# A change to a kernel

A Trainium2 kernel in raw Bass. Each change is traced through the code before it is run; then its result is given, and at the end why.

## The inputs

From the reference program:

~~~python
kernel_name = 'mk_prb_d1_jaxref_r4_2d4126'
~~~

The reference program's inputs, by name, type and shape:

~~~text
L0_attn_x: float32 [8, 512, 256]
L0_attn_W_q: float32 [256, 256]
L0_attn_b_q: float32 [256]
L0_attn_W_k: float32 [256, 256]
L0_attn_b_k: float32 [256]
L0_attn_W_v: float32 [256, 256]
L0_attn_b_v: float32 [256]
L0_attn_W_o: float32 [256, 256]
L0_attn_b_o: float32 [256]
L0_attn_rel_k_table: float32 [5, 16]
L0_attn_rel_v_table: float32 [5, 16]
L0_ffn_W_r: float32 [256, 256]
L0_ffn_W_k: float32 [256, 256]
L0_ffn_W_v: float32 [256, 256]
L0_ffn_mu_r: float32 [256]
L0_ffn_mu_k: float32 [256]
~~~

## The kernel

This version passes the check below. Parts that the changes do not touch are left out, as marked.

~~~python
from contextlib import ExitStack
import numpy as np
import concourse.bass as bass
from concourse import mybir
F32 = mybir.dt.float32
F16 = mybir.dt.float16
F32R = mybir.dt.float32r
I32 = mybir.dt.int32
ALU = mybir.AluOpType
ACT = mybir.ActivationFunctionType
P = 128
HEADS, HD = 16, 16
CH = 2
GROUP = 4
STEPS = 8
SLOTS = 8
LEAD = 3
SCALE = 0.25
M_UNIT = 64.0
TWO_UNITS = float(np.full(2, M_UNIT, np.float16).view(np.float32)[0])
MASKED = -1e30
HIGH_BITS = -4096
EPS = 1e-5
ROOT_GUESS = 0x5F3759DF
NEWTON = 3
KEY_AT = [768, 0, 512, 384]
HEAD_COLS = 1280
FILLS = [
    [(0, 0, 0)],
    [(0, 1, 0), (0, 3, 384)],
    [(1, 0, 0)],
    [(1, 1, 0), (1, 3, 384)],
    [(0, 2, 0), (1, 2, 256)],
]
FILL_SLOT = {0: 0, 1: 1, 3: 2, 4: 3, 6: 4}
MAX_BANK = [n % 3 for n in range(STEPS * SLOTS - 1)] + [1]
JOBS = [
    ("xf", 0, 1, 0, 0, [0]),
    ("xf", 1, 1, 1, 1, [3]),
    ("heads", 2, -1, 0, 0, [4]),
    ("ffn_v", 1, 0, 0, 1, [5, 6, 7, 8]),
    ("q", 0, 1, 0, 0, [9, 9, 10, 10, 11, 11]),
    ("m", 1, 0, 0, 1, [11]),
    ("k", 0, 1, 0, 1, [13, 13, 14, 14, 15, 15]),
    ("q", 1, 1, 1, 0, [16, 16, 17, 17, 19, 19]),
    ("heads", 3, -1, 1, 1, [20]),
    ("k", 1, 1, 1, 0, [21, 21, 22, 22, 23, 23]),
    ("m", 2, 0, 1, 1, [25]),
    ("v", 0, 1, 0, 1, [28, 29, 30, 30]),
    ("pairs", 0, 1, 0, 0, [29]),
    ("band", 0, 1, 0, 0, [31]),
    ("yT", 0, -1, 0, 0, [33]),
    ("yT", 1, -1, 1, 1, [35]),
    ("heads", 0, 0, 2, 1, [37]),
    ("o", 0, -1, 0, 0, [37, 38, 39, 39]),
    ("o", 1, -1, 1, 1, [40, 41, 42, 43]),
    ("m", 3, 0, 2, 0, [41]),
    ("v", 1, 1, 1, 0, [43, 44, 45, 45]),
    ("ffn_k", 0, 1, 0, 1, [46, 46, 46, 47, 47, 47]),
# ... lines 60 to 66 left out
BANK_OF = {(what, which): bank for what, which, _, _, bank, _ in JOBS}
class Batch:
    def __init__(self, offset, register=None):
        self.offset, self.register = offset, register
    def __add__(self, n):
        return Batch(self.offset + n, self.register)
    def __sub__(self, n):
        return self + -n
    @property
    def parity(self):
        return self.offset % 2
    def real(self, batches):
        return self.register is not None or 0 <= self.offset < batches
    def is_first(self, offset):
        return self.register is None and self.offset == offset
    def index(self):
        return self.offset if self.register is None else self.register * 2 + self.offset
class Count:
    def __init__(self, sem, n, first, unit=1):
        self.sem, self.n, self.first, self.unit = sem, n, first, unit
    def after(self, it, pos):
        fixed = (self.n * (it.offset - self.first[0]) + pos - self.first[1] + 1) * self.unit
        if it.register is None:
            return self.sem, max(fixed, 0)
        assert fixed > 0, "an event before the first, in the loop"
        return self.sem, it.register * (2 * self.n * self.unit) + fixed
    def happened(self, it, pos):
        return it.register is not None or (it.offset, pos) >= self.first
def rwkv_attention_block(nc, x, W_q, b_q, W_k, b_k, W_v, b_v, W_o, b_o, rel_k, rel_v, W_r, W_fk, W_fv,
                         mu_r, mu_k, out):
    BATCHES, SEQ, E = x.shape
    TB = SEQ // P
    NG = HEADS // GROUP
# ... lines 100 to 102 left out
    with ExitStack() as ctx:
        def sb(name, shape, dt=F32):
            return ctx.enter_context(nc.sbuf_tensor(name, shape, dt))
        def sem(name):
            return ctx.enter_context(nc.semaphore(name))
# ... lines 108 to 119 left out
        key_mask = sb("key_mask", [P, SEQ])
        x_nat = [sb(f"x_nat{i}", [P, TB, E]) for i in range(2)]
        w_sum = [sb(f"w_sum{i}", [P, TB, E]) for i in range(2)]
        stats = sb("stats", [P, TB, 6])
        mean_var = sb("mean_var", [P, TB, 2])
        rstd, var_eps, root_a, root_b, neg_mean = (sb(n, [P, TB]) for n in ("rstd", "var_eps", "root_a", "root_b", "neg_mean"))
        turns = sb("turns", [P, TB * E])
        xn = turns[:, :].rearrange("p (t n) -> p t n", n=E)
        pair_rows = turns[:, 0:SEQ]
        yT = turns[:, :].rearrange("p (c n) -> p c n", n=SEQ)
        xf = sb("xf", [P, CH, SEQ + 1])
        dx = sb("dx", [P, CH, SEQ])
        xr = sb("xr", [P, CH, SEQ])
        xk = dx
        x_high, x_low = (sb(n, [P, CH, SEQ], F32R) for n in ("x_high", "x_low"))
        cut = sb("cut", [P, SEQ])
# ... lines 136 to 157 left out
        mT = sb("mT", [HEADS, P], F16)
        band_arg = [sb(f"band_arg{g}", [P, 2, GROUP, TB]) for g in range(NG)]
        band_exp = [sb(f"band_exp{g}", [P, 2, GROUP, TB]) for g in range(NG)]
        band_sum = sb("band_sum", [P, GROUP, TB])
        band_a = sb("band_a", [P, TB, GROUP, HD])
        band_b = sb("band_b", [P, TB, GROUP, HD])
        band_v = sb("band_v", [P, TB, GROUP, HD])
        oT = sb("oT", [P, SEQ])
        denom = sb("denom", [P, TB, GROUP])
        inv = sb("inv", [P, TB, GROUP])
        num = sb("num", [P, TB, GROUP, HD])
        y = sb("y", [P, TB, E])
        split_q = [nc.dram_tensor(f"split_q{c}", (2 * P, SEQ), F16, kind="Internal").ap() for c in range(CH)]
        split_k = [nc.dram_tensor(f"split_k{c}", (2 * P, SEQ), F16, kind="Internal").ap() for c in range(CH)]
        bank = [ctx.enter_context(nc.psum_tensor(f"bank{i}", [P, 512], F32)) for i in range(8)]
        max_bank, fill_bank, o_bank, spare = bank[0:3], bank[3:5], bank[5], bank[6:8]
        weights_in = [sem(f"w_{n}_in") for n in ("q", "k", "v", "o", "ffn")]
        rows_in = sem("rows_in")
        consts_ready, vconsts_ready, turned_weights, cols_made = (
            sem(n) for n in ("consts_ready", "vconsts_ready", "turned_weights", "cols_made"))
        weights_taken, cols_taken, rows_ready, zeros_ready, w_halved = (
            sem(n) for n in ("weights_taken", "cols_taken", "rows_ready", "zeros_ready", "w_halved"))
        pool_waited, dve_waited, sp_waited = sem("pool_waited"), sem("dve_waited"), sem("sp_waited")
        def count(name, n, first, unit=1):
            return Count(sem(name), n, first, unit)
        x_loaded = count("x_loaded", 1, (-2, 0), 16)
        ln_step = count("ln_step", 2, (-2, 0))
        centred = count("centred", TB, (-2, 0))
        root_step = count("root_step", 3 * NEWTON + 3, (-2, 0))
        xn_made = count("xn_made", 1, (-2, 0))
        xn_turned = count("xn_turned", 2, (-1, 0))
        xf_stored = count("xf_stored", 2, (-1, 0))
        q_made = count("q_made", 2, (-1, 0))
        q_taken = count("q_taken", 2, (-1, 0))
        q_low = count("q_low", 2, (-1, 0))
        k_made = count("k_made", 2, (-1, 0))
        k_high = count("k_high", 2, (-1, 0))
        k_low = count("k_low", 2, (-1, 0))
        k_taken = count("k_taken", 2, (-1, 0))
        split_stored = [count(f"split_stored{c}", 4, (-1, 0), 16) for c in range(CH)]
        stack_loaded = [count(f"stack_loaded{g}", 6, (0 if g == 3 else -1, 0), 16) for g in range(NG)]
        pairs_summed = count("pairs_summed", 1, (-1, 0))
        pairs_taken = count("pairs_taken", 1, (-1, 0))
        band_turned = count("band_turned", 1, (-1, 0))
        band_taken = count("band_taken", 1, (-1, 0))
        v_made = count("v_made", 2, (-1, 0))
        v_taken = count("v_taken", 2, (-1, 0))
        v_own_made = count("v_own_made", 2, (-1, 0))
        v_shifted = count("v_shifted", 3, (-1, 0), 16)
        dx_made = count("dx_made", 2, (-1, 0))
        x_halved = count("x_halved", 2, (-1, 0))
        x_high_made = count("x_high_made", 2, (-1, 0))
        xk_high_made = count("xk_high_made", 2, (-1, 0))
        x_rested = count("x_rested", 2, (-1, 0))
        xk_halved = count("xk_halved", 2, (-1, 0))
# ... lines 213 to 230 left out
        m_copied = count("m_copied", 4, (-1, 3))
        m_row = [count(f"m_row{g}", 1, (-1 if g == 0 else 0, 0), 16) for g in range(NG)]
        scored = count("scored", 40, (0, 0))
        probs_made = count("probs_made", 40, (0, 0))
# ... lines 235 to 250 left out
        def spare_free(job, it):
            n, at, bank = job - 1, it, JOBS[job][4]
            while True:
                if n < 0:
                    n, at = n + len(JOBS), at - 1
                what, _, ahead, pos, b, _ = JOBS[n]
                if b == bank and (at.offset < -1 or (at + ahead).real(BATCHES)):
                    return last_read[what].after(at, pos)
                n -= 1
        def iterations(eng, body):
            for b in (-2, -1, 0):
                body(Batch(b))
            with eng.Fori(0, 3) as i:
                body(Batch(1, i))
                body(Batch(2, i))
            for b in (7, 8):
                body(Batch(b))
        def has_ln(it):
            return it.register is not None or it.offset <= 6
        def max_target(it, s):
            return (it, s + LEAD) if s + LEAD < STEPS else (it + 1, s + LEAD - STEPS)
        def max_back(n):
            back = 1
            while MAX_BANK[n - back] != MAX_BANK[n]:
                back += 1
            return back
        SETTLE = {1: (0, 1), 3: (0, 2), 5: (0, 3), 7: (1, 0)}
        TAIL = {0: (-1, 2), 2: (-1, 3), 4: (0, 0), 6: (0, 1)}
        TAKE = (5, 21, 38, 51)
        BAND = {1: (-1, 3), 3: (0, 0), 5: (0, 1), 7: (0, 2)}
# ... lines 281 to 283 left out
        def _(sp):
            def load_weights():
                for n, (src, dst) in enumerate(((W_q, w_whole[0]), (W_k, w_whole[1]), (W_v, w_v), (W_o, w_o))):
                    sp.dma_start(dst[:, :, :], src.rearrange("(c p) n -> p c n", p=P)).then_inc(weights_in[n], 16)
                for n, src in enumerate((W_r, W_fk, W_fv)):
                    sp.dma_start(probs[0][:, n, 0:CH * E].rearrange("p (c n) -> p c n", c=CH),
                                 src.rearrange("(c p) n -> p c n", p=P)).then_inc(weights_in[4], 16)
# ... lines 291 to 306 left out
            def store_split(it, c):
                for n, (src, dst, half, ready) in enumerate((
                        (qh, split_q, 0, q_taken), (ql, split_q, 1, q_low),
                        (kh, split_k, 0, k_high), (kl, split_k, 1, k_low))):
                    if n == 0 and (it.register is not None or it.offset >= 0):
                        for g in (2 * c, 2 * c + 1):
                            sp.wait_ge(*stack_loaded[g].after(it if g == 3 else it - 1, 5))
                            sp.sem_inc(sp_waited, 1)
                    sp.wait_ge(*ready.after(it, c))
                    sp.dma_start(dst[c].rearrange("(h l e) t -> h l e t", l=2, e=HD)[:, half, :, :],
                                 src[:, c, :]).then_inc(split_stored[c].sem, 16)
            def body(it):
# ... lines 319 to 321 left out
                if has_ln(it):
                    if it.register is not None or it.offset > -2:
                        sp.wait_ge(*ln_step.after(late, 0))
                        sp.sem_inc(sp_waited, 1)
                    if it.register is not None or it.offset >= 0:
# ... lines 327 to 329 left out
                    sp.dma_start(x_nat[it.parity][:, :, :], x_rows[bass.ds(where, 1)].rearrange("o p t e -> p (o t) e")
                                 if it.register is not None else x_rows[where]).then_inc(x_loaded.sem, 16)
                if it.is_first(-2):
                    load_weights()
# ... lines 334 to 340 left out
                if late.real(BATCHES):
                    for j in range(2):
                        sp.wait_ge(*summed.after(it, j))
                        at = late.index()
                        dst = (out_rows[bass.ds(at, 1)].rearrange("o p t e -> p (o t) e")
                               if it.register is not None else out_rows[at])
                        sp.dma_start(dst[:, 2 * j:2 * j + 2, :], w_sum[late.parity][:, 2 * j:2 * j + 2, :]).then_inc(out_stored[j].sem, 16)
                if nxt.real(BATCHES):
                    sp.wait_ge(*v_taken.after(it, 1))
# ... lines 350 to 360 left out
        def _(pool):
# ... lines 362 to 386 left out
            def split_q_low(it, c):
                pool.wait_ge(*q_taken.after(it, c))
                pool.wait_ge(*split_stored[c].after(it - 1, 3))
                nc.gpsimd.tensor_tensor(ql[:, c, :], qf[:, c, :], qh[:, c, :], ALU.subtract).then_inc(q_low.sem, 1)
            def split_k_low(it, c):
                pool.wait_ge(*k_high.after(it, c))
                pool.wait_ge(*split_stored[c].after(it - 1, 3))
                nc.gpsimd.tensor_tensor(kl[:, c, :], kf[:, c, :], kh[:, c, :], ALU.subtract).then_inc(k_low.sem, 1)
            def body(it):
                nxt = it + 1
                for s in range(STEPS):
                    if s == 0 and nxt.real(BATCHES):
                        for c in range(CH):
                            pool.wait_ge(*x_high_made.after(it, c))
                            nc.gpsimd.tensor_tensor(x_low[:, c, :], xf[:, c, 1:SEQ + 1], x_high[:, c, :].bitcast(F32),
                                                    ALU.subtract).then_inc(x_rested.sem, 1)
                        for c in range(CH):
                            pool.wait_ge(*xf_stored.after(it, c))
                            if c == 0:
                                pool.wait_ge(*ffn_k_made.after(it - 1, 1))
                            nc.gpsimd.tensor_tensor(dx[:, c, :], xf[:, c, 0:SEQ], xf[:, c, 1:SEQ + 1],
                                                    ALU.subtract).then_inc(dx_made.sem, 1)
                    if s == 1 and it.real(BATCHES):
                        pool.wait_ge(*ffn_v_taken.after(it, 0))
# ... lines 411 to 440 left out
                    if s == 4 and nxt.real(BATCHES):
                        for c in range(CH):
                            pool.wait_ge(*xk_high_made.after(it, c))
                            nc.gpsimd.tensor_tensor(x_low[:, c, :], xk[:, c, :], x_high[:, c, :].bitcast(F32),
                                                    ALU.subtract).then_inc(xk_rested.sem, 1)
                    if s in BAND and (it + BAND[s][0]).real(BATCHES):
                        at, g = it + BAND[s][0], BAND[s][1]
# ... lines 448 to 460 left out
                        nc.gpsimd.tensor_tensor(band_a[:, :, :, :], own, e_own.unsqueeze(3).to_broadcast(wide),
                                                ALU.mult).then_inc(band_step.sem, 1)
                        nc.gpsimd.tensor_tensor(band_b[:, :, :, :], prev, e_prev.unsqueeze(3).to_broadcast(wide),
                                                ALU.mult).then_inc(band_step.sem, 1)
                        pool.wait_ge(*band_step.after(at, 3 * pos + 2))
                        nc.gpsimd.tensor_tensor(band_v[:, :, :, :], band_a[:, :, :, :], band_b[:, :, :, :],
# ... lines 467 to 482 left out
        def _(act):
# ... lines 484 to 491 left out
            def take_weights():
                for n, dst in enumerate((w_rT, w_whole[2], w_fvT)):
                    act.wait_ge(turned_weights, n + 1)
                    nc.scalar.activation(dst[:, :, :], bank[3 + n][:, :].rearrange("p (c n) -> p c n", c=CH),
                                         ACT.Copy, scale=0.5 if dst is w_fvT else 1.0).then_inc(weights_taken, 1)
            def take_cols():
                act.wait_ge(cols_made, 1)
                nc.scalar.activation(cols[:, :, :], o_bank[:, 0:12].rearrange("p (a c) -> p a c", c=CH),
                                     ACT.Copy).then_inc(cols_taken, 1)
                act.wait_ge(cols_taken, 1)
            def take_gate(it, j):
                act.wait_ge(*gate_made.after(it, j))
                act.wait_ge(*ffn_added.after(it if j else it - 1, 1 - j))
                nc.scalar.activation(gate[:, 2 * j:2 * j + 2, :],
                                     spare[BANK_OF["gate", j]][:, :].rearrange("p (t n) -> p t n", t=2),
                                     ACT.Tanh, scale=0.5).then_inc(gate_taken.sem, 1)
            def body(it):
                nxt, late = it + 1, it - 1
                for s in range(STEPS):
                    for k in range(SLOTS):
                        n = SLOTS * s + k
                        if k == 0 and s in TAIL and (it + TAIL[s][0]).real(BATCHES):
# ... lines 514 to 516 left out
                            nc.scalar.activation(oT[:, :], o_bank[:, :], ACT.Copy).then_inc(o_taken.sem, 1)
                        if n == 5 and it.is_first(-1):
                            take_cols()
                        if n == 8 and it.is_first(-1):
                            take_weights()
                        if n in (1, 4) and nxt.real(BATCHES):
# ... lines 523 to 528 left out
                        if n in (3, 6, 35, 37) and nxt.real(BATCHES):
                            c = int(n in (6, 37))
                            halved, done = (x_halved, x_high_made) if n < 8 else (xk_halved, xk_high_made)
                            act.wait_ge(*halved.after(it, c))
                            act.wait_ge(*(ffn_k_made.after(late, 1) if n < 8 else k_made.after(it, 1)))
                            nc.scalar.activation(x_high[:, c, :], cut[:, :],
                                                 ACT.Copy).then_inc(done.sem, 1)
                        if s in SETTLE and n == {1: 12, 3: 26, 5: 42, 7: 59}[s] and (it + SETTLE[s][0]).real(BATCHES):
                            at, g = it + SETTLE[s][0], SETTLE[s][1]
                            act.wait_ge(*m_turned.after(at, g - 1))
                            before = (at, g - 1) if g else (at - 1, 3)
                            act.wait_ge(*m_row[before[1]].after(before[0] - (before[1] == 0), 0))
                            nc.scalar.activation(mT[:, :], spare[BANK_OF["m", g]][0:HEADS, 0:P // 2].bitcast(F16),
# ... lines 542 to 566 left out
                            nc.scalar.activation(pair_rows[:, :], spare[BANK_OF["pairs", 0]][:, :],
                                                 ACT.Copy).then_inc(pairs_taken.sem, 1)
                        if n == 32 and nxt.real(BATCHES):
                            act.wait_ge(*band_turned.after(it, 0))
                            nc.scalar.activation(band[nxt.parity][:, :, :, :].rearrange("p t a (c h) -> p (t a c) h", h=8),
                                                 spare[BANK_OF["band", 0]][:, :].rearrange("p (g w) -> p g w", w=32)[:, :, 0:8],
                                                 ACT.Copy).then_inc(band_taken.sem, 1)
                        if s in SETTLE and (it + SETTLE[s][0]).real(BATCHES):
                            at, g = it + SETTLE[s][0], SETTLE[s][1]
                            if k == 3:
                                act.wait_ge(*band_shifted.after(at, g - 1))
                                act.wait_ge(*band_values.after(at - 1, g + 1))
                                nc.scalar.activation(band_exp[g][:, :, :, :], band_arg[g][:, :, :, :], ACT.Exp,
                                                     scale=SCALE).then_inc(band_exped.sem, 1)
                        if n in (34, 36) and late.real(BATCHES):
                            c = (n - 34) // 2
                            act.wait_ge(*y_turned.after(it, c))
                            if nxt.real(BATCHES):
                                act.wait_ge(*band_taken.after(it, 0))
                            nc.scalar.activation(yT[:, c, :], spare[BANK_OF["yT", c]][:, :],
                                                 ACT.Copy).then_inc(yT_stored.sem, 1)
                        if n in (48, 54) and nxt.real(BATCHES):
                            c = (n - 48) // 6
                            act.wait_ge(*ffn_k_made.after(it, c))
                            act.wait_ge(*ffn_k_taken.after(late, c))
                            nc.scalar.activation(ffn_act[:, c, :], spare[BANK_OF["ffn_k", c]][:, :],
                                                 ACT.Relu).then_inc(relu_made.sem, 1)
                        if n in range(44, 49) and has_ln(it):
                            if n < 44 + TB:
                                t = n - 44
                                if t == 0:
                                    act.wait_ge(*ln_step.after(it, 1))
                                    if nxt.real(BATCHES):
                                        act.wait_ge(*band_turned.after(it, 0))
                                    if late.real(BATCHES):
                                        act.wait_ge(*o_made.after(it, 1))
                                nc.scalar.activation(xn[:, t, :], x_nat[it.parity][:, t, :], ACT.Identity,
                                                     bias=neg_mean[:, t:t + 1]).then_inc(centred.sem, 1)
                            if n > 44:
                                t = n - 45
                                act.wait_ge(*centred.after(it, t))
                                last = nc.scalar.activation(xn[:, t, :], xn[:, t, :], ACT.Copy, scale=rstd[:, t:t + 1])
                                if t == TB - 1:
                                    last.then_inc(xn_made.sem, 1)
                        if n == 57 and nxt.real(BATCHES):
                            take_gate(it, 0)
                        if k in FILL_SLOT and it.real(BATCHES):
                            f, g, i0 = FILL_SLOT[k], s // 2, 2 * (s % 2)
                            b, parts = (5 * s + f) % 2, FILLS[f]
                            act.wait_ge(*scored.after(it, 5 * s + f))
                            if f == 0 and s % 2 == 0:
                                act.wait_ge(*o_added.after(it, g - 1))
                            if f == 4:
                                dst = probs[g % 2][:, i0:i0 + 2, KEY_AT[2]:KEY_AT[2] + 256]
                                src = fill_bank[b][:, :].rearrange("p (h w) -> p h w", h=2)
                            else:
                                h, j, _ = parts[0]
                                dst = probs[g % 2][:, i0 + h, KEY_AT[j]:KEY_AT[j] + 512]
                                src = fill_bank[b][:, :]
                            nc.scalar.activation(dst, src, ACT.Exp, scale=SCALE).then_inc(probs_made.sem, 1)
                if nxt.real(BATCHES):
                    take_gate(it, 1)
            iterations(act, body)
        @block.vector
        def _(dve):
            def make_rows():
                dve.wait_ge(rows_in, 8 * 16)
                per_head = "p (h d) -> p h d"
                first_rel = rel_row[:, 0, :].unsqueeze(1).to_broadcast([1, HEADS, HD])
                nc.vector.tensor_tensor(rows[0:1, 1, :].rearrange(per_head, d=HD),
                                        b_k_row[:, :].rearrange(per_head, d=HD), first_rel, ALU.add)
                for n, r in ((2, 2), (3, 1)):
                    nc.vector.tensor_tensor(rows[0:1, n, :].rearrange(per_head, d=HD),
                                            rel_row[:, r, :].unsqueeze(1).to_broadcast([1, HEADS, HD]), first_rel,
                                            ALU.subtract)
                nc.vector.tensor_scalar(rows[0:1, 4:6, :], mu_rows[:, :, :], -1.0, 1.0, ALU.mult,
                                        ALU.add).then_inc(rows_ready, 1)
            def add_value_biases():
                per_head = "p (h d) -> p h d"
                for r in range(3):
                    wide = lambda n: rel_v_all[:, n, :].unsqueeze(1).to_broadcast([P, HEADS, HD])
                    first = wide(2) if r == 2 else b_v_all[:, :].rearrange(per_head, d=HD)
                    nc.vector.tensor_tensor(v_bias[:, r, :].rearrange(per_head, d=HD), first, wide(r % 2),
                                            ALU.subtract if r == 2 else ALU.add).then_inc(vconsts_ready, 1)
            def halve_weights(n):
                whole, high, low = w_whole[n], w_high[n], w_low[n]
                if n > 0:
                    dve.wait_ge(*x_high_made.after(Batch(-1), 1))
                part = cut[:, :].rearrange("p (c n) -> p c n", c=CH)
                nc.vector.tensor_scalar(part.bitcast(I32), whole[:, :, :].bitcast(I32), HIGH_BITS, None,
                                        ALU.bitwise_and).then_inc(w_halved, 1)
                dve.wait_ge(w_halved, 3 * n + 1)
                nc.vector.tensor_copy(high[:, :, :], part).then_inc(w_halved, 1)
                dve.wait_ge(w_halved, 3 * n + 2)
                nc.vector.tensor_tensor(low[:, :, :], whole[:, :, :], high[:, :, :].bitcast(F32),
                                        ALU.subtract).then_inc(w_halved, 1)
            def halve_x(it, c, src, made, done):
                dve.wait_ge(*(x_high_made if made is xf_stored else xk_high_made).after(it, c - 1))
                if made is xf_stored:
                    dve.wait_ge(*xf_stored.after(it, c))
                else:
                    dve.wait_ge(*mixed.after(it, 2 + c))
                nc.vector.tensor_scalar(cut[:, :].bitcast(I32), src.bitcast(I32), HIGH_BITS, None,
                                        ALU.bitwise_and).then_inc(done.sem, 1)
            def finish_setup():
                dve.wait_ge(vconsts_ready, 3)
                dve.wait_ge(consts_ready, 15)
                dve.wait_ge(cols_taken, 1)
            def take_heads(it, s):
                at, g = it + TAIL[s][0], TAIL[s][1]
                src = spare[BANK_OF["heads", g]][:, :].rearrange("p (t h d) -> p t h d", t=TB, h=GROUP)
                dve.wait_ge(*heads_turned.after(at, g + 2))
                dve.wait_ge(*band_values.after(at, g + 1))
                dve.wait_ge(*y_made.after(at, g + 1))
                nc.vector.tensor_tensor(denom[:, :, :], src[:, :, :, HD],
                                        band_sum[:, :, :].rearrange("p h t -> p t h"),
                                        ALU.add).then_inc(head_step.sem, 1)
                nc.vector.tensor_tensor(num[:, :, :, :], src[:, :, :, 0:HD], band_v[:, :, :, :],
                                        ALU.add).then_inc(heads_taken.sem, 1)
            def invert(it, s):
                at, g = it + TAIL[s][0], TAIL[s][1]
                dve.wait_ge(*head_step.after(at, 2 * g + 4))
                nc.vector.reciprocal(inv[:, :, :], denom[:, :, :]).then_inc(head_step.sem, 1)
            def normalise(it, s):
                at, g = it + TAIL[s][0], TAIL[s][1]
                dve.wait_ge(*heads_taken.after(at, g + 2))
                dve.wait_ge(*head_step.after(at, 2 * g + 5))
                nc.vector.tensor_tensor(y[:, :, GROUP * g * HD:GROUP * (g + 1) * HD].rearrange("p t (h d) -> p t h d", d=HD),
                                        num[:, :, :, :], inv[:, :, :].unsqueeze(3).to_broadcast([P, TB, GROUP, HD]),
                                        ALU.mult).then_inc(y_made.sem, 1)
            def root_step_at(it, n):
                bits = mybir.dt.int32
                dve.wait_ge(*(root_step.after(it, n - 1) if n else ln_aggr.after(it, 0)))
                if n == 0:
                    nc.vector.tensor_scalar(neg_mean[:, :], mean_var[:, :, 0], -1.0, None, ALU.mult)
                    made = nc.vector.tensor_scalar(var_eps[:, :], mean_var[:, :, 1], EPS, None, ALU.add)
                elif n == 1:
                    made = nc.vector.tensor_scalar(root_a[:, :].bitcast(bits), var_eps[:, :].bitcast(bits), 1, None,
                                                   ALU.logical_shift_right)
                elif n == 2:
                    made = nc.vector.tensor_scalar(rstd[:, :].bitcast(bits), root_a[:, :].bitcast(bits), -1,
                                                   ROOT_GUESS, ALU.mult, ALU.add)
                elif n % 3 == 0:
                    made = nc.vector.scalar_tensor_tensor(root_a[:, :], rstd[:, :], -0.5, rstd[:, :], ALU.mult, ALU.mult)
                elif n % 3 == 1:
                    made = nc.vector.tensor_tensor(root_b[:, :], root_a[:, :], var_eps[:, :], ALU.mult)
                else:
                    made = nc.vector.scalar_tensor_tensor(rstd[:, :], root_b[:, :], 1.5, rstd[:, :], ALU.add, ALU.mult)
                made.then_inc(root_step.sem, 1)
                if n == 3 * NEWTON + 2:
                    dve.wait_ge(*root_step.after(it, n))
                    dve.sem_inc(ln_step.sem, 1)
            def settle_max(it, s):
                at, g = it + SETTLE[s][0], SETTLE[s][1]
                apart = beside[:, :, GROUP * g:GROUP * (g + 1)].rearrange("p t h -> p h t")
                dve.wait_ge(*max_taken.after(at, 8 * (2 * g + 1 - LEAD) + 7))
                if g == 0:
                    dve.wait_ge(*beside_made.after(at - 1, 2))
                nc.vector.scalar_tensor_tensor(m16[g][:, :, :], mx[g][:, :, :], -1.0 / M_UNIT, apart,
                                               ALU.mult, ALU.min).then_inc(m_rounded.sem, 1)
            def prepare_band(it, n):
                scores = band[(it + 1).parity]
                if n == 0:
                    dve.wait_ge(*band_taken.after(it, 0))
                    made = nc.vector.memset(scores[0:1, 0, 1, :], MASKED)
                elif n == 1:
                    dve.wait_ge(*beside_made.after(it, 0))
                    made = nc.vector.tensor_tensor(beside[:, :, :], scores[:, :, 0, :], scores[:, :, 1, :], ALU.max)
                else:
                    dve.wait_ge(*beside_made.after(it, 1))
                    made = nc.vector.tensor_scalar(beside[:, :, :], beside[:, :, :], -1.0 / M_UNIT, None, ALU.mult)
                made.then_inc(beside_made.sem, 1)
            def shift_band(it, s):
                at, g = it + SETTLE[s][0], SETTLE[s][1]
                pair = band[at.parity][:, :, :, GROUP * g:GROUP * (g + 1)]
                dve.wait_ge(*m_rounded.after(at, g - 1))
                dve.wait_ge(*band_exped.after(at - 1, g - 1))
                for n in range(2):
                    last = nc.vector.scalar_tensor_tensor(band_arg[g][:, n], m16[g][:, :, :], M_UNIT,
                                                          pair[:, :, n, :].rearrange("p t h -> p h t"),
                                                          ALU.mult, ALU.add)
                last.then_inc(band_shifted.sem, 1)
            def body(it):
                nxt, late = it + 1, it - 1
                for s in range(STEPS):
                    for k in range(SLOTS):
                        n = SLOTS * s + k
                        if it.is_first(-1):
                            if n == 0:
                                make_rows()
# ... lines 757 to 774 left out
                        if n in (9, 62) and (it + n // 62).real(BATCHES):
                            at, j, pos = (it, 1, 0) if n == 9 else (nxt, 0, 1)
                            dve.wait_ge(*ffn_v_made.after(it, pos))
                            dve.wait_ge(*gate_taken.after(at - 1, j))
                            half = gate[:, 2 * j:2 * j + 2, :]
                            nc.vector.scalar_tensor_tensor(half, half, 1.0,
                                                           spare[BANK_OF["ffn_v", j]][:, :].rearrange("p (t n) -> p t n", t=2),
                                                           ALU.add, ALU.mult).then_inc(ffn_v_taken.sem, 1)
                        if n in (18, 19, 26, 27) and nxt.real(BATCHES):
                            c, part = (n - 18) // 8, (n - 18) % 8
                            if part == 0:
                                dve.wait_ge(*k_high.after(it, c))
                                dve.wait_ge(*q_taken.after(it, c))
                                dve.wait_ge(*pairs_summed.after(late, 0))
                                dve.wait_ge(*v_shifted.after(late, 2))
                                nc.vector.scalar_tensor_tensor(band_prod[:, 0, c, :], kf[:, c, :], cols[:, 2, c:c + 1],
                                                               qf[:, c, :], ALU.add, ALU.mult)
                            else:
                                nc.vector.scalar_tensor_tensor(band_prod[:, 1, c, 1:SEQ], kf[:, c, 0:SEQ - 1],
                                                               cols[:, 3, c:c + 1], qf[:, c, 1:SEQ],
                                                               ALU.add, ALU.mult).then_inc(k_taken.sem, 1)
                        if n in (2, 5) and nxt.real(BATCHES):
                            c = n // 5
                            halve_x(it, c, xf[:, c, 1:SEQ + 1], xf_stored, x_halved)
                        if n in (34, 35) and nxt.real(BATCHES):
                            c = n - 34
                            halve_x(it, c, xk[:, c, :], None, xk_halved)
                        if n in (13, 15, 28, 30) and nxt.real(BATCHES):
                            c = (13, 15, 28, 30).index(n) % 2
                            dst, row = (xr, 4) if n < 28 else (xk, 5)
                            dve.wait_ge(*dx_made.after(it, c))
                            if n >= 28:
                                dve.wait_ge(*mixed.after(it, c))
                            nc.vector.scalar_tensor_tensor(dst[:, c, :], dx[:, c, :], cols[:, row, c:c + 1],
                                                           xf[:, c, 1:SEQ + 1], ALU.mult,
                                                           ALU.add).then_inc(mixed.sem, 1)
                        if n in (31, 32, 46, 47) and nxt.real(BATCHES):
                            j, r = (n - 31) // 15, (n - 31) % 15
                            src = spare[BANK_OF["v", j]][:, :].rearrange("p (t h d) -> p t h d", t=2, h=HEADS)
                            if r == 0:
                                dve.wait_ge(*v_made.after(it, j))
                            if n == 31:
                                dve.wait_ge(*pairs_summed.after(it, 0))
                            ts = slice(2 * j, 2 * j + 2)
                            dst = (v0[nxt.parity][:, ts, :, 0:HD],
                                   v_next[:, ts, :].rearrange("p t (h d) -> p t h d", d=HD))[r]
                            bias = v_bias[:, r, :].rearrange("p (h d) -> p h d", d=HD).unsqueeze(1)
                            last = nc.vector.tensor_tensor(dst, src, bias.to_broadcast([P, 2, HEADS, HD]), ALU.add)
                            if r == 1:
                                last.then_inc(v_taken.sem, 1)
                        if n in (40, 44) and late.real(BATCHES):
                            j = (n - 40) // 4
                            dve.wait_ge(*o_made.after(it, j))
                            dve.wait_ge(*ffn_added.after(late, 0))
                            w = w_sum[late.parity][:, 2 * j:2 * j + 2, :]
                            nc.vector.tensor_tensor(w, w,
                                                    spare[BANK_OF["o", j]][:, :].rearrange("p (t n) -> p t n", t=2),
                                                    ALU.add).then_inc(summed.sem, 1)
                        if n in (49, 55) and nxt.real(BATCHES):
                            c = (n - 49) // 6
                            dve.wait_ge(*relu_made.after(it, c))
                            nc.vector.scalar_tensor_tensor(ffn_act[:, c, :], spare[BANK_OF["ffn_k", c]][:, :], 0.0,
                                                           ffn_act[:, c, :], ALU.max, ALU.mult).then_inc(ffn_k_taken.sem, 1)
                        if n in (10, 11, 12, 14) and has_ln(it):
                            t = (10, 11, 12, 14).index(n)
                            if t == 0:
                                dve.wait_ge(*x_loaded.after(it, 0))
                            last = nc.vector.bn_stats(stats[:, t, :], x_nat[it.parity][:, t, :])
                            if t == TB - 1:
                                last.then_inc(ln_step.sem, 1)
                        if n == 17 and has_ln(it):
                            dve.wait_ge(*xn_made.after(late, 0))
                            dve.wait_ge(*ln_step.after(it, 0))
                            dve.sem_inc(dve_waited, 1)
                            for t in range(TB):
                                last = nc.vector.bn_aggr(mean_var[:, t, :], stats[:, t, :])
                            last.then_inc(ln_aggr.sem, 1)
                        if n in range(30, 30 + 3 * NEWTON + 3) and has_ln(it):
                            root_step_at(it, n - 30)
                        if n in (51, 52, 53) and nxt.real(BATCHES):
                            prepare_band(it, n - 51)
                        at, pair = max_target(it, s)
                        if at.real(BATCHES):
                            g, i, qb = pair // 2, 2 * (pair % 2) + k // 4, TB - 1 - k % 4
                            width = P * (qb + 1)
                            dve.wait_ge(*max_scored.after(it, 8 * s + k))
                            dve.sem_inc(dve_waited, 1)
                            nc.vector.tensor_tensor_reduce(out=max_bank[MAX_BANK[n]][:, 0:width], in0=max_bank[MAX_BANK[n]][:, 0:width],
                                                           in1=key_mask[:, SEQ - width:SEQ], scale=1.0,
                                                           scalar=MASKED, op0=ALU.add, op1=ALU.max,
                                                           accum_out=mx[g][:, i, qb:qb + 1]).then_inc(max_taken.sem, 1)
            ln_aggr = count("ln_aggr", 1, (-2, 0))
            iterations(dve, body)
        @block.tensor
        def _(pe):
            def turn_weights():
                pe.wait_ge(weights_in[4], 3 * 16)
                pe.wait_ge(cols_taken, 1)
                for n in range(3):
                    for ci in range(CH):
                        for di in range(CH):
                            at = E * di + P * ci
                            last = nc.tensor.transpose(bank[3 + n][:, E * ci + P * di:E * ci + P * (di + 1)],
                                                       probs[0][:, n, at:at + P], ident[:, :])
                    last.then_inc(turned_weights, 1)
            def turn_rows():
                pe.wait_ge(rows_ready, 1)
                for r in range(6):
                    for c in range(CH):
                        last = nc.tensor.matmul(o_bank[:, CH * r + c:CH * r + c + 1], rows[0:1, r, P * c:P * (c + 1)],
                                                one[:, :], start=True, stop=True)
                last.then_inc(cols_made, 1)
# ... lines 887 to 906 left out
            def spare_work(it, job, n):
                what, which, ahead, pos, b, parts = JOBS[job]
                of, late, dst = it + ahead, it - 1, spare[b]
                token_blocks = dict(v=(w_v, xf, 1, v_made), o=(w_o, yT, 0, o_made), gate=(w_rT, xr, 0, gate_made),
                                    ffn_v=(w_fvT, ffn_act, 0, ffn_v_made))
                channel_blocks = dict(q=(0, q_made), k=(1, k_made), ffn_k=(2, ffn_k_made))
                if n == 0:
                    pe.wait_ge(*spare_free(job, it))
                if what in token_blocks:
                    if n == 0:
                        if what == "o":
                            pe.wait_ge(*yT_stored.after(it, 1))
                        if what == "ffn_v":
                            pe.wait_ge(*ffn_k_taken.after(it if which == 0 else late, 1))
                        if what == "gate":
                            pe.wait_ge(*mixed.after(it, 1))
# ... lines 923 to 926 left out
                    at = first + P * (2 * which + t)
                    last = nc.tensor.matmul(dst[:, E * t:E * (t + 1)], src[:, ci, at:at + P], weights[:, ci, :],
                                            start=(ci == 0), stop=(ci == CH - 1))
                    if n == 3:
                        last.then_inc(done.sem, 1)
                elif what in channel_blocks:
                    if n == 0:
                        pe.wait_ge(*(xk_rested if what == "ffn_k" else x_rested).after(it, 1))
                    w, done = channel_blocks[what]
                    ci, pair = n // 3, n % 3
                    weights = (w_high, w_high, w_low)[pair][w]
                    src = (x_high, x_low, x_high)[pair]
                    last = nc.tensor.matmul(dst[:, :], weights[:, ci, P * which:P * (which + 1)],
                                            src[:, ci, :], start=(n == 0), stop=(n == 3 * CH - 1))
                    if n == 3 * CH - 1:
# ... lines 942 to 952 left out
                elif what == "xf":
                    pe.wait_ge(*xn_made.after(late, 0))
                    for t in range(TB):
                        last = nc.tensor.transpose(dst[:, P * t:P * (t + 1)], xn[:, t, P * which:P * (which + 1)], ident[:, :])
# ... lines 957 to 975 left out
            def body(it):
                for s in range(STEPS):
                    for k in range(SLOTS):
# ... lines 979 to 981 left out
                        if at.real(BATCHES):
                            g, i, qb = pair // 2, 2 * (pair % 2) + k // 4, TB - 1 - k % 4
                            if pair % 2 == 0 and k == 0:
                                pe.wait_ge(*stack_loaded[g].after(at if g == 3 else at - 1, 5))
                            pe.wait_ge(*max_taken.after(it, 8 * s + k - max_back(8 * s + k)))
                            nc.tensor.matmul(max_bank[MAX_BANK[8 * s + k]][:, 0:P * (qb + 1)], q_stack[g][:, i, P * qb:P * (qb + 1)],
                                             k_stack[g][:, i, 0:P * (qb + 1)], start=True,
                                             stop=True).then_inc(max_scored.sem, 1)
                        if k in FILL_SLOT and it.real(BATCHES):
                            f, g, i0 = FILL_SLOT[k], s // 2, 2 * (s % 2)
                            b, parts = (5 * s + f) % 2, FILLS[f]
                            if f == 0 and s % 2 == 0:
                                pe.wait_ge(*m_row[g].after(it - 1 if g == 0 else it, 0))
                            pe.wait_ge(*probs_made.after(it, 5 * s + f - 2))
                            for h, j, col in parts:
# ... lines 997 to 1023 left out
_INS = ["L0_attn_x", "L0_attn_W_q", "L0_attn_b_q", "L0_attn_W_k", "L0_attn_b_k", "L0_attn_W_v", "L0_attn_b_v",
        "L0_attn_W_o", "L0_attn_b_o", "L0_attn_rel_k_table", "L0_attn_rel_v_table", "L0_ffn_W_r", "L0_ffn_W_k",
        "L0_ffn_W_v", "L0_ffn_mu_r", "L0_ffn_mu_k"]
def kernel(**inputs):
# ... lines 1028 to 1033 left out
    for name in _INS:
        a = _np.ascontiguousarray(inputs[name])
        arrays[f"in_{name}_dram"] = a
        args.append(nc.dram_tensor(f"in_{name}_dram", a.shape, _mybir.dt.from_np(a.dtype), kind="ExternalInput").ap())
    shape = inputs["L0_attn_x"].shape
    args.append(nc.dram_tensor("out_0_dram", shape, _mybir.dt.float32, kind="ExternalOutput").ap())
# ... lines 1040 to 1043 left out
~~~

## The check

Each version is built for the chip and then run in the instruction-level simulator with its race detector on. The run must end, and the outputs must be finite and agree with the reference within bounds. A version can fail by a data race, a semaphore race, a deadlock, NaN or inf, wrong values, a read of memory that it has not written, or a refusal by the build. The simulator fills memory that was never written with NaN and refuses most reads of bytes that still belong to an earlier tile. The race detector takes semaphore waits and drains, with what follows from them, as order. Queue order serves between TensorE's matmuls and transposes, except in the row-tile case below; on another engine it does not order a compute instruction's write after an earlier compute instruction's read, whatever the distance. It also counts as data races, when nothing orders them, two engines on one PSUM bank and 32-partition quadrant, reads included; two matmuls from different row tiles of one tiling mode into one bank and quadrant; and two Pool instructions in which different Q7 cores both read or both write the same 16 partitions, the cores being counted from each operand's start partition. A wait on an engine's compute instruction covers its earlier compute instructions. Most reads of SBUF or PSUM bytes last written under another tensor's name are refused, padding included.

## Change 1, to the kernel above

~~~diff
--- before.py
+++ after.py
@@ -27,9 +27,9 @@
 HEAD_COLS = 1280
 FILLS = [
     [(0, 0, 0)],
-    [(0, 1, 0), (0, 3, 384)],
+    [(0, 3, 384), (0, 1, 0)],
     [(1, 0, 0)],
-    [(1, 1, 0), (1, 3, 384)],
+    [(1, 3, 384), (1, 1, 0)],
     [(0, 2, 0), (1, 2, 256)],
 ]
 FILL_SLOT = {0: 0, 1: 1, 3: 2, 4: 3, 6: 4}
@@ -182,7 +182,7 @@
             return Count(sem(name), n, first, unit)
         x_loaded = count("x_loaded", 1, (-2, 0), 16)
         ln_step = count("ln_step", 2, (-2, 0))
-        centred = count("centred", TB, (-2, 0))
+        centred = count("centred", TB, (-1, 0))
         root_step = count("root_step", 3 * NEWTON + 3, (-2, 0))
         xn_made = count("xn_made", 1, (-2, 0))
         xn_turned = count("xn_turned", 2, (-1, 0))
@@ -591,7 +591,7 @@
                             act.wait_ge(*ffn_k_taken.after(late, c))
                             nc.scalar.activation(ffn_act[:, c, :], spare[BANK_OF["ffn_k", c]][:, :],
                                                  ACT.Relu).then_inc(relu_made.sem, 1)
-                        if n in range(44, 49) and has_ln(it):
+                        if n in range(44, 49) and has_ln(it) and not it.is_first(-2):
                             if n < 44 + TB:
                                 t = n - 44
                                 if t == 0:
@@ -620,7 +620,7 @@
                                 dst = probs[g % 2][:, i0:i0 + 2, KEY_AT[2]:KEY_AT[2] + 256]
                                 src = fill_bank[b][:, :].rearrange("p (h w) -> p h w", h=2)
                             else:
-                                h, j, _ = parts[0]
+                                h, j, _ = parts[-1]
                                 dst = probs[g % 2][:, i0 + h, KEY_AT[j]:KEY_AT[j] + 512]
                                 src = fill_bank[b][:, :]
                             nc.scalar.activation(dst, src, ACT.Exp, scale=SCALE).then_inc(probs_made.sem, 1)
@@ -830,6 +830,12 @@
                             nc.vector.tensor_tensor(w, w,
                                                     spare[BANK_OF["o", j]][:, :].rearrange("p (t n) -> p t n", t=2),
                                                     ALU.add).then_inc(summed.sem, 1)
+                        if n == 44 and it.is_first(-2):
+                            dve.wait_ge(*ln_step.after(it, 1))
+                            for t in range(TB):
+                                last = nc.vector.tensor_scalar(xn[:, t, :], x_nat[0][:, t, :], mean_var[:, t, 0:1],
+                                                               rstd[:, t:t + 1], ALU.subtract, ALU.mult)
+                            last.then_inc(xn_made.sem, 1)
                         if n in (49, 55) and nxt.real(BATCHES):
                             c = (n - 49) // 6
                             dve.wait_ge(*relu_made.after(it, c))
@@ -849,8 +855,9 @@
                             for t in range(TB):
                                 last = nc.vector.bn_aggr(mean_var[:, t, :], stats[:, t, :])
                             last.then_inc(ln_aggr.sem, 1)
-                        if n in range(30, 30 + 3 * NEWTON + 3) and has_ln(it):
-                            root_step_at(it, n - 30)
+                        root_slot = 18 if it.is_first(-1) else 30
+                        if n in range(root_slot, root_slot + 3 * NEWTON + 3) and has_ln(it):
+                            root_step_at(it, n - root_slot)
                         if n in (51, 52, 53) and nxt.real(BATCHES):
                             prepare_band(it, n - 51)
                         at, pair = max_target(it, s)
~~~

### Trace

1. The hunks, in order.
   - `FILLS[1]` and `FILLS[3]` list the j=3 part before the j=1 part. This touches `fill_bank` and `scored`.
   - `centred` starts at (-1, 0) instead of (-2, 0).
   - The ACT block for n in 44..48 skips iteration -2. It touches `xn`, `centred` and `xn_made`.
   - The ACT exp takes `parts[-1]` instead of `parts[0]`.
   - At iteration -2, n=44, DVE has a wait and four `tensor_scalar` instructions from `x_nat[0]`, `mean_var` and `rstd` into `xn`, with one increment of `xn_made`.
   - The root steps of iteration -1 run in slots 18..29 instead of 30..41.

2. Fill geometry. `KEY_AT = [768, 0, 512, 384]` puts j=1 at 0..383 and j=3 at 384..511 of a head's 1280 columns. In the bank the j=1 part starts at column 0 and the j=3 part at column 384, as before. Does the exp still land at 0? For fills 1 and 3, `parts[-1]` is (0, 1, 0) and (1, 1, 0), so `KEY_AT[1] = 0`, width 512, and `h` is unchanged. Fills 0 and 2 have a single part, so first and last are the same tuple. Fill 4 takes its own branch. The destinations are the same bytes.

3. Does the order of the two parts matter on PE? Both write one bank (512 fp32). The Trainium skill's page on PSUM says that `first_mm` clears the written bits of the whole 2 KiB bank in the quadrants written, and leaves the data. A part that is complete before the next part's `first_mm` therefore keeps its values. The matmuls in `for h, j, col in parts:`, with their start flags and the `scored` increment, are left out, so the flags cannot be checked. The printed wait `probs_made.after(it, 5 * s + f - 2)` stands before the loop and protects the whole bank for either order. No printed line depends on which part is first, other than the one changed in step 2. A small doubt stays on the flags.

4. `centred` values. `after` gives 4 * (offset + 1) + pos + 1. At iteration -1 ACT makes four increments and waits for 1..4; at iteration 0 it waits for 5..8. In the loop with i=0, offset 1 gives 9..12 and offset 2 gives 13..16; with i=2 the register term adds 2 * 8 = 16. At iteration 7 `has_ln` is false. The counts match the increments, since iteration -2 neither increments nor waits.

5. Does another wait on `centred` lose its force? Lines 327-329, on SP before the `x_nat` load, are left out. If one named iteration -2, `max(fixed, 0)` would make it 0. The order needed for iteration 0's load into `x_nat[0]` is after DVE's read at iteration -2. SP waits on `ln_step.after(late, 0)`, which is 3 at iteration 0. That is the last `bn_stats` of iteration -1, later on DVE than the four `tensor_scalar` instructions, and a wait on an engine's compute instruction covers its earlier compute instructions. The load is ordered by a printed line. In the loop, an index two back has offset -1 or 0 and gives a positive value, so the assertion would hold.

6. The operands of the new DVE instructions. `x_nat[0][:, t, :]` and `xn[:, t, :]` are both [128, E] fp32 in SBUF. The two scalars `mean_var[:, t, 0:1]` and `rstd[:, t:t + 1]` are [128, 1] fp32; the Trainium skill's VectorE page lets an instruction take two such scalars if they share a dtype. Everything starts at partition 0. (x - mean) * rstd equals the ACT pair's (x + neg_mean) * rstd up to rounding, and `rstd` is the positive root from the Newton steps.

7. Are those operands written and visible at n=44? The load is waited for at n=10 by `x_loaded.after(it, 0)`. `bn_aggr` is at n=17, and root step 0 at n=30 waits on `ln_aggr`. Root step 11 is at n=41, followed by `root_step.after(it, n)` and `sem_inc(ln_step)`. `ln_step` is 1 after `bn_stats` and 2 after n=41; the new wait `ln_step.after(it, 1)` asks for 2. The VectorE page warns that the drain does not make a same-engine read-after-write safe; here the explicit waits do. No deadlock arises, since the increment precedes the wait in DVE's own stream.

8. Users of `turns`, which holds `xn`, `pair_rows` and `yT`. At iteration -2 neither `nxt` nor `late` is real, so no printed line uses it otherwise. At iteration -1 the two xf jobs on PE wait on `xn_made.after(late, 0)` = 1, which DVE's last instruction gives; that covers all four. ACT's later write of `pair_rows` drains the pairs result in `spare`, produced by PE after the xf transposes; its wait is in a left-out line. ACT's `xn` writes at n=44 wait on `band_turned.after(it, 0)`, a still later PE event. DVE's write reaches ACT through PE's wait on `xn_made`.

9. Two engines now increment `xn_made`. Could ACT's increment of iteration -1 satisfy the wait for 1? ACT first waits for `ln_step` 4. DVE gives that after root step 11 of iteration -1, which follows its own `xn_made.after(late, 0)` >= 1 wait at n=17. So DVE's increment always precedes ACT's. At iteration 0, DVE and PE wait for 2, which takes both increments. In the loop one increment per iteration comes from ACT, as the count assumes.

10. Write-after-read on the statistics at iteration -1. `bn_aggr` at n=17 overwrites `mean_var`, which the new instructions read, and root step 2 at n=20 overwrites `rstd`. Queue order alone would not serve on DVE, but the n=17 wait for `xn_made` >= 1 stands before `bn_aggr` and covers both. `neg_mean` of iteration -2 has no reader left.

11. The moved root steps. At iteration -1, n=17 issues `bn_aggr`, and n=18 runs step 0 with its wait on `ln_aggr`. Steps 1..11 fall in n=19..29 and each waits on its predecessor. Twelve increments remain per iteration, so `root_step` reaches 24 as before. `ln_step` goes to 3 at n=14 and 4 at n=29, still below ACT's use at n=44. Does the sharing of slots 18, 19, 26, 27 and 28 disturb anything? The band products and the `xk` mix use `band_prod`, `cols`, `kf`, `qf`, `dx` and `xf`, none of which the root steps touch. The root steps wait only on DVE events, so no cycle can form. For iterations 0 and up, `root_slot` is 30; `is_first` is false with a register.

12. What the removed ACT work took with it: at iteration -2, ACT's wait on `ln_step` 2. At iteration -1 its first `x_nat` use still waits for `ln_step` 4, which follows DVE's `x_loaded` wait for that batch. ACT's `neg_mean` and `rstd` reads are covered by the same wait. At iteration 0, DVE waits for `xn_made` 2 before rewriting them.

13. Weighing. No printed line leaves an access unordered, a count short or an operand illegal. The riskiest new access is DVE's write of `xn` with its increment of a semaphore that ACT also increments; `dve.wait_ge(*xn_made.after(late, 0))` ahead of the `ln_step` increment closes it. What remains is the unseen start flags of the reordered fill parts. The forecast is a pass.

Verdict before the run: it passes the check (chance of passing: 85 in 100).

### Result

The version passed the check.

## Why change 1 passed

A near version deadlocked:

~~~text
DeadlockException: Deadlock detected!
simulate(): machine quiescent with 11 timeline(s) still parked — deadlock:
  Core 0: ACT waits for an instruction of its own.
  The program has branches, so an instruction said to be still to come may never run.
  Core 0: ACT is stuck at I-1422 (Activation, kernel.py:608): centred (Sem120) is 2 and must be >= 5. ACT I-1423 (Activation, kernel.py:603) would add 1, but comes 1 instruction after this wait, on the same engine; 13 more instructions would add to it.
[cut]
~~~

From that version to this one:

~~~diff
--- before.py
+++ after.py
@@ -183,5 +183,5 @@
         x_loaded = count("x_loaded", 1, (-2, 0), 16)
         ln_step = count("ln_step", 2, (-2, 0))
-        centred = count("centred", TB, (-2, 0))
+        centred = count("centred", TB, (-1, 0))
         root_step = count("root_step", 3 * NEWTON + 3, (-2, 0))
         xn_made = count("xn_made", 1, (-2, 0))
@@ -800,10 +800,9 @@
                             c = n - 34
                             halve_x(it, c, xk[:, c, :], None, xk_halved)
-                        mix_slots = (13, 15, 16, 17) if it.is_first(-1) else (13, 15, 28, 30)
-                        if n in mix_slots and nxt.real(BATCHES):
-                            c = mix_slots.index(n) % 2
-                            dst, row = (xr, 4) if n < mix_slots[2] else (xk, 5)
+                        if n in (13, 15, 28, 30) and nxt.real(BATCHES):
+                            c = (13, 15, 28, 30).index(n) % 2
+                            dst, row = (xr, 4) if n < 28 else (xk, 5)
                             dve.wait_ge(*dx_made.after(it, c))
-                            if n >= mix_slots[2]:
+                            if n >= 28:
                                 dve.wait_ge(*mixed.after(it, c))
                             nc.vector.scalar_tensor_tensor(dst[:, c, :], dx[:, c, :], cols[:, row, c:c + 1],
~~~

The place most easily broken was the count on `centred`. The change stops ACT's centring block at iteration -2 with `not it.is_first(-2)`, so ACT's first increments come at iteration -1. `Count.after` computes its target from `first`; `count("centred", TB, (-1, 0))` makes the wait for t=0 at iteration -1 equal 4·0 + 0 + 1 = 1.

The near version kept `(-2, 0)`, which gives 4·(-1 + 2) + 0 + 1 = 5. ACT had centred t=0 at n=44 and t=1 at n=45, so the message reads 2 where at least 5 is required. I-1422 is the scaling by `rstd` that follows, and I-1423, the next centring, stands behind it on the same engine. ACT therefore waits for itself. The rule comes from the code and the message: the counted origin must match the first iteration that increments. The mix-slot lines also differ, but the message's semaphore and arithmetic need only the `centred` line.

The other new risk is `xn_made`, now raised by DVE once and by ACT afterwards. DVE's n=17 wait `xn_made.after(late, 0)` is 1 at iteration -1 and precedes `ln_step` 4, which ACT needs first. The same wait protects `mean_var` and `rstd` before their rewrite.

The trace in hindsight. Step 4 decided it: it recounted `centred` from the new origin as 1..4 at iteration -1, 5..8 at iteration 0, 9..16 for the first loop trip, and 16 more at i=2, all of which agree with `Count.after`. Steps 9 and 10 closed the shared `xn_made` and the rewritten statistics with the right wait. Steps 3, 5 and 8 touched left-out lines: the fill matmuls' start flags, SP's lines before the load, and the wait for the pairs result. The pass settles in the simulator the doubt about the reordered fill parts; it shows nothing of those flags on the chip.

To carry over. When an iteration's work moves to another engine, recompute each computed wait target on the old engine's semaphore from the first iteration that still increments it, and order the two engines' increments wherever they share a semaphore and one engine's increment could satisfy a wait meant for the other's.
